# Start-value credits for the adjacency-count semaphores, and removal of loop-head waits in the attention loop

A Trainium2 kernel in raw Bass, reviewed for correctness before it was run.

## The reference

~~~python
import numpy as np
import jax
import jax.numpy as jnp
def _softmax(x, axis=-1):
    return jax.nn.softmax(x, axis=axis)
def _gelu(x):
    return jax.nn.gelu(x, approximate=True)
def _silu(x):
    return jax.nn.silu(x)
def _sigmoid(x):
    return jax.nn.sigmoid(x)
def _layernorm(x, axis=-1, eps=1e-05):
    m = jnp.mean(x, axis=axis, keepdims=True)
    v = jnp.var(x, axis=axis, keepdims=True)
    return (x - m) / jnp.sqrt(v + eps)
def _scatter_add(tgt, idx, src, axis=0):
    return tgt.at[idx].add(src)
def _segment_sum(src, seg, n):
    return jax.ops.segment_sum(src, seg, n)
kernel_name = 'mk_gnn_ffn_d2_gnn_r8_b639d5'
def setup_inputs(seed: int=0):
    np.random.seed(seed)
    _w = jnp.asarray
    def _rec_inputs():
        import jax
        import jax.numpy as jnp
        _gk = jax.random.key(seed)
        x = -8.776e-05 + 1 * jax.random.normal(jax.random.fold_in(_gk, 1), (1250, 512), jnp.float32)
        src = jax.random.randint(jax.random.fold_in(_gk, 2), (20000,), 0, 1250, jnp.int32)
        dst = jax.random.randint(jax.random.fold_in(_gk, 3), (20000,), 0, 1250, jnp.int32)
        _o = jnp.argsort(dst, stable=True)
        src = src[_o]
        dst = dst[_o]
        return (x, src, dst)
    x, src, dst = _rec_inputs()
    def _L0_gnn_setup():
        import jax, jax.numpy as jnp
        import numpy as np
        N = 1250
        D = 512
        H = 4 * D
        E = 20000
        K = 8
        DELTA = D // K
        def _gcn_conv(x, W, b, src, dst, norm, n):
            msgs = x[src] * norm[:, None]
            agg = jax.ops.segment_sum(msgs, dst, num_segments=n)
            return agg @ W + b
        key = jax.random.key(seed)
        k0, k1, k2, k3, k4, k5 = jax.random.split(key, 6)
        x_all = jax.random.normal(k0, (N, D), dtype=jnp.float32)
        edge_index = jax.random.randint(k1, (2, E), 0, N, dtype=jnp.int64)
        s1 = 1.0 / np.sqrt(D)
        s2 = 1.0 / np.sqrt(H)
        W1 = jax.random.uniform(k2, (D, H), jnp.float32, -s1, s1)
        b1 = jnp.zeros((H,), jnp.float32)
        W2 = jax.random.uniform(k3, (H, D), jnp.float32, -s2, s2)
        b2 = jnp.zeros((D,), jnp.float32)
        return {'x_all': x_all, 'max_iter': 10, 'ix': 0, 'edge_index': edge_index, 'aug_loss': 0, 'W1': W1, 'b1': b1, 'W2': W2, 'b2': b2}
    _L0_gnn_all = _L0_gnn_setup()
    _L0_gnn_in = {k: v for k, v in _L0_gnn_all.items() if k in ('W1', 'b1', 'W2', 'b2')}
    del _L0_gnn_all
    def _L0_ffn_setup():
        import jax, jax.numpy as jnp
        import numpy as np
        B, S, D, H, E = (4, 256, 512, 8, 8)
        FF = 4 * D
        HD = D // H
        EPS = 1e-05
        def _layernorm(x, g, b):
            mu = jnp.mean(x, axis=-1, keepdims=True)
            var = jnp.mean((x - mu) ** 2, axis=-1, keepdims=True)
            return (x - mu) * jax.lax.rsqrt(var + EPS) * g + b
        key = jax.random.key(seed)
        ks = jax.random.split(key, 16)
        s = 0.02
        return {'x': jax.random.normal(ks[0], (B, S, D), dtype=jnp.float32), 'ln1_g': jnp.ones((D,), jnp.float32), 'ln1_b': jnp.zeros((D,), jnp.float32), 'Wq': jax.random.normal(ks[1], (D, D), jnp.float32) * s, 'bq': jnp.zeros((D,), jnp.float32), 'Wk': jax.random.normal(ks[2], (D, D), jnp.float32) * s, 'bk': jnp.zeros((D,), jnp.float32), 'Wv': jax.random.normal(ks[3], (D, D), jnp.float32) * s, 'bv': jnp.zeros((D,), jnp.float32), 'Wo': jax.random.normal(ks[4], (D, D), jnp.float32) * s, 'bo': jnp.zeros((D,), jnp.float32), 'gate_W': jax.random.normal(ks[5], (D, E), jnp.float32) * s, 'gate_b': jnp.zeros((E,), jnp.float32), 'W1': jax.random.normal(ks[6], (E, D, FF), jnp.float32) * s, 'b1': jnp.zeros((E, FF), jnp.float32), 'W2': jax.random.normal(ks[7], (E, FF, D), jnp.float32) * s, 'b2': jnp.zeros((E, D), jnp.float32)}
    _L0_ffn_all = _L0_ffn_setup()
    _L0_ffn_in = {k: v for k, v in _L0_ffn_all.items() if k in ('ln1_g', 'ln1_b', 'Wq', 'bq', 'Wk', 'bk', 'Wv', 'bv', 'Wo', 'bo', 'gate_W', 'gate_b', 'W1', 'b1', 'W2', 'b2')}
    del _L0_ffn_all
    def _L1_gnn_setup():
        import jax, jax.numpy as jnp
        import numpy as np
        N_NODES = 4096
        N_EDGES = 32768
        D = 512
        NUM_EXPERTS = 4
        TOP_K = 2
        LAYERS = 2
        key = jax.random.key(seed)
        ks = jax.random.split(key, 8)
        x = jax.random.normal(ks[0], (N_NODES, D), dtype=jnp.float32)
        edge_index = jax.random.randint(ks[1], (2, N_EDGES), 0, N_NODES, dtype=jnp.int64)
        s = 1.0 / np.sqrt(D)
        gate_W = jax.random.uniform(ks[2], (D, NUM_EXPERTS), jnp.float32, -s, s)
        gate_b = jax.random.uniform(ks[3], (NUM_EXPERTS,), jnp.float32, -s, s)
        Wl = jax.random.uniform(ks[4], (NUM_EXPERTS, LAYERS, D, D), jnp.float32, -s, s)
        bl = jax.random.uniform(ks[5], (NUM_EXPERTS, LAYERS, D), jnp.float32, -s, s)
        Wr = jax.random.uniform(ks[6], (NUM_EXPERTS, LAYERS, D, D), jnp.float32, -s, s)
        return {'x': x, 'gate_W': gate_W, 'gate_b': gate_b, 'Wl': Wl, 'bl': bl, 'Wr': Wr, 'edge_index': edge_index}
    _L1_gnn_all = _L1_gnn_setup()
    _L1_gnn_in = {k: v for k, v in _L1_gnn_all.items() if k in ('gate_W', 'gate_b', 'Wl', 'bl', 'Wr')}
    del _L1_gnn_all
    def _L1_ffn_setup():
        import jax, jax.numpy as jnp
        import numpy as np
        B, S, D, F, E = (8, 512, 512, 256, 8)
        INIT_LAMBDA = 0.2
        LN_EPS = 1e-05
        LN_MERGE = 0.03
        key = jax.random.key(seed)
        ks = jax.random.split(key, 12)
        n = lambda k, shp, s=1.0: jax.random.normal(k, shp, dtype=jnp.float32) * s
        return {'hidden_states': n(ks[0], (B, S, D)), 'gfc1_w': n(ks[1], (D, D), 0.01), 'gfc1_b': jnp.zeros((D,), jnp.float32), 'gfc2_w': n(ks[2], (E, D), 0.01), 'gfc2_b': jnp.full((E,), INIT_LAMBDA, dtype=jnp.float32), 'W1': n(ks[3], (F, D), 0.02), 'b1': jnp.zeros((F,), jnp.float32), 'W2': n(ks[4], (D, F), 0.02), 'b2': jnp.zeros((D,), jnp.float32), 'ln_g': jnp.ones((D,), jnp.float32), 'ln_b': jnp.zeros((D,), jnp.float32), 'tv_W1': n(ks[5], (E, F, D), 0.02), 'tv_b1': n(ks[6], (E, F), 0.02), 'tv_W2': n(ks[7], (E, D, F), 0.02), 'tv_b2': n(ks[8], (E, D), 0.02), 'tv_ln_g': n(ks[9], (E, D), 0.02), 'tv_ln_b': n(ks[10], (E, D), 0.02)}
    _L1_ffn_all = _L1_ffn_setup()
    _L1_ffn_in = {k: v for k, v in _L1_ffn_all.items() if k in ('gfc1_w', 'gfc1_b', 'gfc2_w', 'gfc2_b', 'W1', 'b1', 'W2', 'b2', 'ln_g', 'ln_b', 'tv_W1', 'tv_b1', 'tv_W2', 'tv_b2', 'tv_ln_g', 'tv_ln_b')}
    del _L1_ffn_all
    return {'x': x, 'src': src, 'dst': dst, 'L0_gnn_W1': _L0_gnn_in['W1'], 'L0_gnn_b1': _L0_gnn_in['b1'], 'L0_gnn_W2': _L0_gnn_in['W2'], 'L0_gnn_b2': _L0_gnn_in['b2'], 'L0_ffn_ln1_g': _L0_ffn_in['ln1_g'], 'L0_ffn_ln1_b': _L0_ffn_in['ln1_b'], 'L0_ffn_Wq': _L0_ffn_in['Wq'], 'L0_ffn_bq': _L0_ffn_in['bq'], 'L0_ffn_Wk': _L0_ffn_in['Wk'], 'L0_ffn_bk': _L0_ffn_in['bk'], 'L0_ffn_Wv': _L0_ffn_in['Wv'], 'L0_ffn_bv': _L0_ffn_in['bv'], 'L0_ffn_Wo': _L0_ffn_in['Wo'], 'L0_ffn_bo': _L0_ffn_in['bo'], 'L0_ffn_gate_W': _L0_ffn_in['gate_W'], 'L0_ffn_gate_b': _L0_ffn_in['gate_b'], 'L0_ffn_W1': _L0_ffn_in['W1'], 'L0_ffn_b1': _L0_ffn_in['b1'], 'L0_ffn_W2': _L0_ffn_in['W2'], 'L0_ffn_b2': _L0_ffn_in['b2'], 'L1_gnn_gate_W': _L1_gnn_in['gate_W'], 'L1_gnn_gate_b': _L1_gnn_in['gate_b'], 'L1_gnn_Wl': _L1_gnn_in['Wl'], 'L1_gnn_bl': _L1_gnn_in['bl'], 'L1_gnn_Wr': _L1_gnn_in['Wr'], 'L1_ffn_gfc1_w': _L1_ffn_in['gfc1_w'], 'L1_ffn_gfc1_b': _L1_ffn_in['gfc1_b'], 'L1_ffn_gfc2_w': _L1_ffn_in['gfc2_w'], 'L1_ffn_gfc2_b': _L1_ffn_in['gfc2_b'], 'L1_ffn_W1': _L1_ffn_in['W1'], 'L1_ffn_b1': _L1_ffn_in['b1'], 'L1_ffn_W2': _L1_ffn_in['W2'], 'L1_ffn_b2': _L1_ffn_in['b2'], 'L1_ffn_ln_g': _L1_ffn_in['ln_g'], 'L1_ffn_ln_b': _L1_ffn_in['ln_b'], 'L1_ffn_tv_W1': _L1_ffn_in['tv_W1'], 'L1_ffn_tv_b1': _L1_ffn_in['tv_b1'], 'L1_ffn_tv_W2': _L1_ffn_in['tv_W2'], 'L1_ffn_tv_b2': _L1_ffn_in['tv_b2'], 'L1_ffn_tv_ln_g': _L1_ffn_in['tv_ln_g'], 'L1_ffn_tv_ln_b': _L1_ffn_in['tv_ln_b']}
def reference(x, src, dst, L0_gnn_W1, L0_gnn_b1, L0_gnn_W2, L0_gnn_b2, L0_ffn_ln1_g, L0_ffn_ln1_b, L0_ffn_Wq, L0_ffn_bq, L0_ffn_Wk, L0_ffn_bk, L0_ffn_Wv, L0_ffn_bv, L0_ffn_Wo, L0_ffn_bo, L0_ffn_gate_W, L0_ffn_gate_b, L0_ffn_W1, L0_ffn_b1, L0_ffn_W2, L0_ffn_b2, L1_gnn_gate_W, L1_gnn_gate_b, L1_gnn_Wl, L1_gnn_bl, L1_gnn_Wr, L1_ffn_gfc1_w, L1_ffn_gfc1_b, L1_ffn_gfc2_w, L1_ffn_gfc2_b, L1_ffn_W1, L1_ffn_b1, L1_ffn_W2, L1_ffn_b2, L1_ffn_ln_g, L1_ffn_ln_b, L1_ffn_tv_W1, L1_ffn_tv_b1, L1_ffn_tv_W2, L1_ffn_tv_b2, L1_ffn_tv_ln_g, L1_ffn_tv_ln_b):
    import jax
    import jax.numpy as jnp
    def _L0_gnn_ref(x_all, max_iter, ix, edge_index, aug_loss, W1, b1, W2, b2):
        import jax, jax.numpy as jnp
        import numpy as np
        N = 1250
        D = 512
        H = 4 * D
        E = 20000
        K = 8
        DELTA = D // K
        def _gcn_conv(x, W, b, src, dst, norm, n):
            msgs = x[src] * norm[:, None]
            agg = jax.ops.segment_sum(msgs, dst, num_segments=n)
            return agg @ W + b
        n = x_all.shape[0]
        loop = jnp.arange(n, dtype=edge_index.dtype)
        src = jnp.concatenate([edge_index[0], loop])
        dst = jnp.concatenate([edge_index[1], loop])
        deg = jax.ops.segment_sum(jnp.ones_like(src, dtype=x_all.dtype), dst, num_segments=n)
        dinv = jnp.where(deg > 0, jax.lax.rsqrt(deg), 0.0)
        norm = dinv[src] * dinv[dst]
        x = _gcn_conv(x_all, W1, b1, src, dst, norm, n)
        z = jax.nn.relu(x)
        z = _gcn_conv(z, W2, b2, src, dst, norm, n)
        zk = z.reshape(n, K, DELTA)
        nrm = jnp.sqrt(jnp.sum(zk * zk, axis=2, keepdims=True))
        zk = zk / jnp.maximum(nrm, 1e-12)
        return zk.reshape(n, D)
    def _L0_ffn_ref(x, ln1_g, ln1_b, Wq, bq, Wk, bk, Wv, bv, Wo, bo, gate_W, gate_b, W1, b1, W2, b2):
        import jax, jax.numpy as jnp
        import numpy as np
        B, S, D, H, E = (4, 256, 512, 8, 8)
        FF = 4 * D
        HD = D // H
        EPS = 1e-05
        def _layernorm(x, g, b):
            mu = jnp.mean(x, axis=-1, keepdims=True)
            var = jnp.mean((x - mu) ** 2, axis=-1, keepdims=True)
            return (x - mu) * jax.lax.rsqrt(var + EPS) * g + b
        b, s, d = x.shape
        q = (x @ Wq + bq).reshape(b, s, H, HD)
        k = (x @ Wk + bk).reshape(b, s, H, HD)
        v = (x @ Wv + bv).reshape(b, s, H, HD)
        scores = jnp.einsum('bqhd,bkhd->bhqk', q, k) / jnp.sqrt(jnp.float32(HD))
        attn = jax.nn.softmax(scores, axis=-1)
        o = jnp.einsum('bhqk,bkhd->bqhd', attn, v).reshape(b, s, d) @ Wo + bo
        h = _layernorm(x + o, ln1_g, ln1_b)
        t = h.reshape(b * s, d)
        probs = jax.nn.softmax(t @ gate_W + gate_b, axis=-1)
        idx = jnp.argmax(probs, axis=-1)
        gw = jnp.max(probs, axis=-1)
        hid = jax.nn.gelu(jnp.einsum('nd,edf->enf', t, W1) + b1[:, None, :])
        out_all = jnp.einsum('enf,efd->end', hid, W2) + b2[:, None, :]
        onehot = jax.nn.one_hot(idx, E, dtype=t.dtype)
        out = jnp.einsum('ne,end->nd', onehot, out_all)
        out = out * gw[:, None]
        return out.reshape(b, s, d)
    def _L1_gnn_ref(x, gate_W, gate_b, Wl, bl, Wr, edge_index):
        import jax, jax.numpy as jnp
        import numpy as np
        N_NODES = 4096
        N_EDGES = 32768
        D = 512
        NUM_EXPERTS = 4
        TOP_K = 2
        LAYERS = 2
        n = x.shape[0]
        src, dst = (edge_index[0], edge_index[1])
        gates = jax.nn.softmax(x @ gate_W + gate_b, axis=-1)
        top_v, top_i = jax.lax.top_k(gates, TOP_K)
        deg = jax.ops.segment_sum(jnp.ones((src.shape[0],), x.dtype), dst, num_segments=n)
        inv_deg = jnp.where(deg > 0, 1.0 / jnp.maximum(deg, 1.0), 0.0)[:, None]
        def sage_conv(h, W_l, b_l, W_r):
            aggr = jax.ops.segment_sum(h[src], dst, num_segments=n) * inv_deg
            return aggr @ W_l + b_l + h @ W_r
        expert_outs = []
        for e in range(NUM_EXPERTS):
            h = x
            for l in range(LAYERS):
                h = sage_conv(h, Wl[e, l], bl[e, l], Wr[e, l])
                h = jax.nn.relu(h)
            expert_outs.append(h)
        expert_outputs = jnp.stack(expert_outs, axis=1)
        sel = jnp.take_along_axis(expert_outputs, top_i[:, :, None], axis=1)
        out = jnp.sum(sel * top_v[:, :, None], axis=1)
        return out
    def _L1_ffn_ref(hidden_states, gfc1_w, gfc1_b, gfc2_w, gfc2_b, W1, b1, W2, b2, ln_g, ln_b, tv_W1, tv_b1, tv_W2, tv_b2, tv_ln_g, tv_ln_b):
        import jax, jax.numpy as jnp
        import numpy as np
        B, S, D, F, E = (8, 512, 512, 256, 8)
        INIT_LAMBDA = 0.2
        LN_EPS = 1e-05
        LN_MERGE = 0.03
        x = hidden_states
        gh = jax.nn.relu(jnp.einsum('bsd,hd->bsh', x, gfc1_w) + gfc1_b)
        g = (jnp.einsum('bsh,eh->bse', gh, gfc2_w) + gfc2_b).mean(axis=1)
        W1m = W1 + jnp.einsum('be,efd->bfd', g, tv_W1)
        b1m = b1 + g @ tv_b1
        W2m = W2 + jnp.einsum('be,edf->bdf', g, tv_W2)
        b2m = b2 + g @ tv_b2
        lng = ln_g + LN_MERGE * (tv_ln_g - ln_g).sum(axis=0)
        lnb = ln_b + LN_MERGE * (tv_ln_b - ln_b).sum(axis=0)
        h = jax.nn.relu(jnp.einsum('bsd,bfd->bsf', x, W1m) + b1m[:, None, :])
        out = jnp.einsum('bsf,bdf->bsd', h, W2m) + b2m[:, None, :]
        res = x + out
        mu = res.mean(axis=-1, keepdims=True)
        var = res.var(axis=-1, keepdims=True)
        return (res - mu) * jax.lax.rsqrt(var + LN_EPS) * lng + lnb
    edge_index = jnp.stack([src, dst])
    x = x + _L0_gnn_ref(_layernorm(x, axis=-1), 10, 0, edge_index, 0, L0_gnn_W1, L0_gnn_b1, L0_gnn_W2, L0_gnn_b2)
    x = x + _L0_ffn_ref(_layernorm(x, axis=-1)[None], L0_ffn_ln1_g, L0_ffn_ln1_b, L0_ffn_Wq, L0_ffn_bq, L0_ffn_Wk, L0_ffn_bk, L0_ffn_Wv, L0_ffn_bv, L0_ffn_Wo, L0_ffn_bo, L0_ffn_gate_W, L0_ffn_gate_b, L0_ffn_W1, L0_ffn_b1, L0_ffn_W2, L0_ffn_b2)[0]
    x = x + _L1_gnn_ref(_layernorm(x, axis=-1), L1_gnn_gate_W, L1_gnn_gate_b, L1_gnn_Wl, L1_gnn_bl, L1_gnn_Wr, edge_index)
    x = x + _L1_ffn_ref(_layernorm(x, axis=-1)[None], L1_ffn_gfc1_w, L1_ffn_gfc1_b, L1_ffn_gfc2_w, L1_ffn_gfc2_b, L1_ffn_W1, L1_ffn_b1, L1_ffn_W2, L1_ffn_b2, L1_ffn_ln_g, L1_ffn_ln_b, L1_ffn_tv_W1, L1_ffn_tv_b1, L1_ffn_tv_W2, L1_ffn_tv_b2, L1_ffn_tv_ln_g, L1_ffn_tv_ln_b)[0]
    return x
_drawn_inputs = setup_inputs
def setup_inputs(seed=0):
    import zlib
    import numpy as np
    out = dict(_drawn_inputs(seed))
    spreads = {'L0_gnn_b1': (0.0, 0.1),
     'L0_gnn_b2': (0.0, 0.1),
     'L0_ffn_ln1_g': (1.0, 0.2),
     'L0_ffn_ln1_b': (0.0, 0.44),
     'L0_ffn_bq': (0.0, 0.8),
     'L0_ffn_bk': (0.0, 2.0),
     'L0_ffn_bv': (0.0, 0.696),
     'L0_ffn_bo': (0.0, 1.281),
     'L0_ffn_gate_b': (0.0, 0.1),
     'L0_ffn_b1': (0.0, 0.611),
     'L0_ffn_b2': (0.0, 0.322),
     'L1_ffn_gfc1_b': (0.0, 0.8),
     'L1_ffn_gfc2_b': (0.20000000298023224, 0.6),
     'L1_ffn_b1': (0.0, 0.684),
     'L1_ffn_b2': (0.0, 0.366),
     'L1_ffn_ln_g': (1.0, 0.2),
     'L1_ffn_ln_b': (0.0, 0.1)}
    factors = {'L0_gnn_W1': 3.156,
     'L0_ffn_Wq': 8.0,
     'L0_ffn_Wk': 8.0,
     'L0_ffn_Wv': 7.21,
     'L0_ffn_Wo': 4.757,
     'L1_gnn_gate_b': 4.861,
     'L1_gnn_bl': 5.734,
     'L1_ffn_gfc1_w': 8.0,
     'L1_ffn_gfc2_w': 8.0,
     'L1_ffn_tv_b1': 8.0,
     'L1_ffn_tv_b2': 8.0,
     'L1_ffn_tv_ln_g': 48.037,
     'L1_ffn_tv_ln_b': 52.376}
    for name, (base, spread) in spreads.items():
        noise = np.random.default_rng([zlib.crc32(name.encode()), seed]).standard_normal(out[name].shape)
        drawn = base * np.exp(spread * noise) if base else spread * noise
        out[name] = jnp.asarray(drawn.astype(out[name].dtype))
    for name, factor in factors.items():
        out[name] = (out[name] * factor).astype(out[name].dtype)
    return out
~~~

## The kernel before

This version passed the check below.

Parts that the change does not touch are left out, as marked.

~~~python
from contextlib import ExitStack
import concourse.bass as bass
from concourse import mybir
F32 = mybir.dt.float32
F32R = mybir.dt.float32r
F16 = mybir.dt.float16
I32 = mybir.dt.int32
ALU = mybir.AluOpType
ACT = mybir.ActivationFunctionType
AX = mybir.AxisListType.X
N = 1250
NE = 20000
P = 125
NT = N // P
D = 512
KD = D // 128
FF = 2048
KF = FF // 128
HEADS, HD = 8, 64
EXPERTS = 8
SAGE = 4
MF = 256
KM = MF // 128
EPS = 1e-5
CHUNKS = [(0, 500), (500, 500), (1000, 250)]
TILES_OF = [range(0, 4), range(4, 8), range(8, 10)]
HALF = N // 2
FIELD = 4096.0
GROUP = 32
GROUPS = NE // P // GROUP
PACKED = HALF // P
DCH = 418
NDC = 3
NPAD = DCH * NDC
SLOTS = 8
# ... lines 36 to 52 left out
def program(nc, t, out, spill, stop=None):
    U = UnitPlan([
# ... lines 55 to 78 left out
    with ctx:
        def sem(name):
            return ctx.enter_context(nc.semaphore(name))
        PS = ctx.enter_context(nc.psum_tensor("PS", [128, 8, 512], F32))
        BASE = 16512
        TOP = 229344
# ... lines 85 to 118 left out
        XS, _ = at("XS", [P, NT, D], F32, 6144)
# ... lines 120 to 132 left out
        ohd, e0 = at("ohd", [P, SLOTS, DCH], F16, e0)
        cnt, e0 = at("cnt", [P, PACKED, DCH], I32, e0)
        assert e0 <= o2, (e0, o2)
        W1, o3 = at("W1", [128, KD, FF], F32, o2)
        ZF, _ = at("ZF", [P, NT, D], F32, o2)
        b2bc, _ = at("b2bc", [P, D], F32, o2 + 20480)
        W2, o4 = at("W2", [128, KF, D], F32, o3)
        x0, _ = at("x0", [P, NT, D], F32, o3)
        cnthi, _ = at("cnthi", [P, PACKED, DCH], I32, o2)
        cntlo, _ = at("cntlo", [P, PACKED, DCH], I32, o2 + 8384)
        zT, o5 = at("zT", [128, KF, 250], F32, o4)
        zsq, _ = at("zsq", [P, 2, D], F32, o4)
# ... lines 145 to 149 left out
        OT, _ = at("OT", [128, KD, N], F32, o)
# ... lines 151 to 177 left out
        XN3, o = at("XN3", [P, NT, D], F32, o)
        o = max(o, o6)
        HH, o = at("HH", [P, NT, D], F32R, o)
        HL, o = at("HL", [P, NT, D], F32R, o)
# ... lines 182 to 214 left out
        names = """unit_ready taken_by_vector taken_by_scalar vector_step scalar_step
            edges_in x_in w1_in w2_in l0b_in xback_in qkvw_in attnb_in wo_in gate_in moeb_in
            w1e_in0 w1e_in1 w2e_in0 w2e_in1 spilled unspilled gate2_in sl_in0 sl_in1 g1_in merge_in tv_in0 tv_in1 tv_in2 tv_in3
            out_stored iota_done ident_done adj_zero onehot_slots onehots_ready counts_by_scalar
            counts_by_vector fields_read adj_ready degree_root dinv_ready
            moments_ready std_ready norm_ready split_hi split_lo h2_hi znorm_sq znorm_sum znorm_root x_ready
            staged_by_vector staged_by_scalar scores_ready rowmax_ready exp_done pt_ready pt_by_vector pt_by_scalar
            pv_ready pv_taken gate_max gate_exp gates_ready wexpT_ready
            bias_added relu_done h1_ready relu2_done row3_ready ghm_ready gate_bc w_merged tail_ready
            const_ready tv_used resid_ready edges_staged bias_staged""".split()
        S = {n: sem(n) for n in names}
# ... lines 226 to 233 left out
        SAGE_V = U.at["sage"][3].count("V")
# ... lines 235 to 301 left out
            for dst, v in ((g2T, rows(t["L1_ffn_gfc2_w"])), (g2bbc, bcast(t["L1_ffn_gfc2_b"], 128)),
                           (g2bcol, t["L1_ffn_gfc2_b"].rearrange("(e a) -> e a", a=1)),
                           (W1m, rows(t["L1_ffn_W1"])), (W2m, rows(t["L1_ffn_W2"])), (m1b, t["L1_ffn_b1"]),
                           (tvb1, t["L1_ffn_tv_b1"]), (tvb2, t["L1_ffn_tv_b2"]), (tvg, t["L1_ffn_tv_ln_g"]),
                           (tvb, t["L1_ffn_tv_ln_b"]), (m2bc, bcast(t["L1_ffn_b2"])),
                           (mgbc, bcast(t["L1_ffn_ln_g"])), (mbbc, bcast(t["L1_ffn_ln_b"]))):
                sp.dma_start(dst[:], v).then_inc(S["merge_in"], 16)
            for n in range(2 * EXPERTS):
                e, second = n // 2, n % 2
                if n >= 4:
                    sp.wait_ge(S["tv_used"], n - 3)
                v = t["L1_ffn_tv_W2"][e] if second else t["L1_ffn_tv_W1"][e]
                k = KM if second else KD
                sp.dma_start(tv[:, n % 4].rearrange("p (k n) -> p k n", k=k), rows(v)).then_inc(S[f"tv_in{n % 4}"], 16)
            n = 0
            for i in range(NT):
                sp.wait_ge(S["tail_ready"], i + 1)
                sp.dma_start(tiles(out)[:, i], XN4[:, i]).then_inc(S["out_stored"], 16)
            sp.wait_ge(S["out_stored"], 16 * NT)
        @block.gpsimd
        def _(pool):
            pool.iota(iota[:], [[1, NPAD]], base=0, channel_multiplier=0, allow_small_or_imprecise_dtypes=True).then_inc(S["iota_done"], 1)
            pool.iota(idx8[:], [[-1, EXPERTS]], base=EXPERTS, channel_multiplier=0, allow_small_or_imprecise_dtypes=True).then_inc(S["iota_done"], 1)
            pool.memset(ident[:], 0.0).then_inc(S["ident_done"], 1)
            pool.memset(onesr[:].bitcast(F32), 1.0).then_inc(S["ident_done"], 1)
            pool.memset(eps[:], EPS).then_inc(S["ident_done"], 1)
            pool.wait_ge(S["ident_done"], 3)
            pool.affine_select(out=ident[:], in_=ident[:], compare_op=ALU.not_equal, fill=1.0, base=0,
                               pattern=[[-1, 128]], channel_multiplier=1).then_inc(S["ident_done"], 1)
            pool.memset(AT[:].bitcast(F32), 0.0).then_inc(S["adj_zero"], 1)
            pool.wait_ge(S["attnb_in"], 64)
            ready(pool, "xt1", NT - 1)
            for i in range(NT):
                pool.tensor_tensor(XN[:, i], XN[:, i], bobc[:], ALU.add).then_inc(S["resid_ready"], 1)
        def pt_out_scalar(act, b, i):
            act.wait_ge(S["pt_ready"], b * 60 + (3 * i + 2))
            act.wait_ge(S["pv_ready"], b * 20 + max(0, i - 1))
            act.activation(PT[:, i % 2, 4:8, :], PS[0:P, 4 + (3 * i + 1) % 3, 0:500].rearrange("p (k n) -> p k n", n=P),
                           ACT.Copy).then_inc(S["pt_by_scalar"], 1)
        @block.scalar
        def _(act):
            TV, TA = S["taken_by_vector"], S["taken_by_scalar"]
            def root(k):
                act.wait_ge(S["moments_ready"], NT * (k + 1))
                if k:
                    act.wait_ge(S["std_ready"], k)
                act.activation(std[:], mv[:, :, 1], ACT.Sqrt, bias=eps[0:P, :]).then_inc(S["std_ready"], 1)
            act.wait_ge(S["ident_done"], 4)
            root(0)
            with act.Fori(0, GROUPS) as g:
                for j in range(NDC):
                    act.wait_ge(S["onehot_slots"], g * (NDC * GROUP) + (SLOTS + (j + 1) * GROUP))
                    act.wait_ge(S["fields_read"], g * NDC + j)
                    for r in range(3):
                        ins = act.activation(cnt[:, r], PS[0:P, r, 0:DCH], ACT.Copy)
                    ins.then_inc(S["counts_by_scalar"], 1)
            for k in range(3):
                ready(act, "degree", k)
                act.activation(rowbc[:, k * DCH:(k + 1) * DCH], bank("degree", k)[:, 0:DCH], ACT.Sqrt).then_inc(TA, 1)
            ready(act, "degree", 3)
            act.activation(dcol[:], bank("degree", 3)[0:P, 0:2 * NT].rearrange("p (t a) -> p t a", a=2)[:, :, 0], ACT.Sqrt).then_inc(TA, 1)
            for i in range(NT):
                act.wait_ge(S["norm_ready"], i + 1)
                act.activation(XH[:, i], XS[:, i], ACT.Copy).then_inc(S["split_hi"], 1)
            act.wait_ge(S["l0b_in"], 64)
            for c in range(5):
                for f in range(1, KF, 2):
                    k = 18 * c + f
                    ready(act, "gcn", k)
                    act.activation(zT[:, f], bank("gcn", k)[:, 0:250], ACT.Relu, bias=l0b1[:, f:f + 1]).then_inc(TA, 1)
                for i in range(2):
                    k, tt = 18 * c + KF + i, 2 * c + i
                    ready(act, "gcn", k)
                    act.activation(XH[:, tt], bank("gcn", k)[0:P, :], ACT.Copy, scale=dcol[:, tt:tt + 1]).then_inc(S["h2_hi"], 1)
            for i in range(NT):
                taken(act, "agg2", i + 1)
                if i >= 2:
                    act.wait_ge(S["znorm_sum"], i - 1)
                act.activation(zsq[:, i % 2], ZF[:, i], ACT.Square).then_inc(S["znorm_sq"], 1)
            act.wait_ge(S["znorm_sum"], NT)
            act.activation(znr[:], znr[:], ACT.Sqrt).then_inc(S["znorm_root"], 1)
            root(1)
            def transposed(name, dst, stride=P):
                for i in range(1, NT, 2):
                    ready(act, name, i)
                    act.activation(dst[:, :, i * P:(i + 1) * P], bank(name, i)[:, 0:KD * P].rearrange("p (k n) -> p k n", k=KD),
                                   ACT.Copy).then_inc(TA, 1)
            transposed("xt1", XNT)
            for n in range(1, 24, 2):
                f, c = (n % 12) // 3, n % 3
                lo, w = CHUNKS[c]
                ready(act, "qkv", n)
                if n < 12:
                    act.wait_ge(S["const_ready"], 1)
                    act.activation(qT[:, f, lo:lo + w], bank("qkv", n)[:, 0:w], ACT.Identity, bias=bq[:, f:f + 1], scale=-0.125).then_inc(TA, 1)
                else:
                    act.activation(kT[:, f, lo:lo + w], bank("qkv", n)[:, 0:w], ACT.Identity, bias=bk[:, f:f + 1]).then_inc(TA, 1)
            with act.Fori(0, HEADS // 2) as b:
                act.wait_ge(S["pv_ready"], b * 20)
                taken(act, "qkv", U.size("qkv"))
                for hh in range(2):
                    act.activation(ks[:, hh:hh + 1], kT[64 * hh:64 * hh + 64, bass.ds(b, 1)], ACT.Copy).then_inc(S["staged_by_scalar"], 1)
                for i in range(20):
                    act.wait_ge(S["rowmax_ready"], b * 20 + (i + 1))
                    act.wait_ge(S["pt_ready"], b * 60 + max(0, 3 * (i - 1)))
                    for k, (lo, w) in enumerate(CHUNKS):
                        act.activation(Pr[:, i % 2, lo:lo + w], PS[0:P, (3 * i + k) % 4, 0:w], ACT.Exp, bias=smb[:, i % 2:i % 2 + 1],
                                       scale=-1.0, accum_out=sms[:, i % 2, k:k + 1]).then_inc(S["exp_done"], 1)
                    if i:
                        pt_out_scalar(act, b, i - 1)
                pt_out_scalar(act, b, 19)
            transposed("ot", OT)
            root(2)
            transposed("ht", XNT)
            act.wait_ge(S["gate_max"], 1)
            act.activation(ga[:], ga[:], ACT.Exp).then_inc(S["gate_exp"], 1)
            with act.Fori(0, EXPERTS) as e:
                u = 0
                act.wait_ge(TA, U.taken("moe", 0, e)[1])
                act.wait_ge(S["gates_ready"], 1)
                act.activation(b1c[:], b1e[:, bass.ds(e, 1)].rearrange("p a k -> p (a k)"), ACT.Copy).then_inc(S["bias_staged"], 1)
                act.wait_ge(S["bias_staged"], e + 1)
                for c, (lo, w) in enumerate(CHUNKS):
                    for f in range(KF):
                        ready(act, "moe", u, e)
                        act.activation(hid[:, f, 0:w], bank("moe", u)[:, 0:w], ACT.Gelu_apprx_tanh, bias=b1c[:, f:f + 1]).then_inc(TA, 1)
                        u += 1
                    u += len(TILES_OF[c])
            root(3)
            transposed("xt2", XNT3)
            for i in range(NT):
                act.wait_ge(S["norm_ready"], 3 * NT + i + 1)
                act.activation(HH[:, i], XN3[:, i], ACT.Copy).then_inc(S["split_hi"], 1)
            act.wait_ge(S["gate_max"], 2)
            act.activation(ga[:, :, 0:SAGE], ga[:, :, 0:SAGE], ACT.Exp).then_inc(S["gate_exp"], 1)
# ... lines 437 to 466 left out
        def _(dve):
            TV, TA = S["taken_by_vector"], S["taken_by_scalar"]
            steps = [0]
            def did(ins):
                ins.then_inc(S["vector_step"], 1)
                steps[0] += 1
                return steps[0]
            def own(n, extra=0):
                dve.wait_ge(S["vector_step"], extra + n)
            def moments(i, src):
                own(did(dve.bn_stats(bnst[:, i], src)))
                dve.bn_aggr(mv[:, i], bnst[:, i]).then_inc(S["moments_ready"], 1)
            def inverse(k):
                dve.wait_ge(S["std_ready"], k + 1)
                own(did(dve.reciprocal(rstd[:], std[:])))
            def normalized(i, dst, src):
                return dve.tensor_scalar(dst, src, mv[:, i, 0:1], rstd[:, i:i + 1], ALU.subtract, ALU.mult)
            dve.wait_ge(S["edges_in"], 32)
            did(dve.tensor_copy(srcf[:], srci[:]))
            own(did(dve.tensor_copy(dstf[:], dsti[:])))
            own(did(dve.tensor_scalar(srcq[:], srcf[:], float(HALF), None, ALU.is_ge)))
            did(dve.tensor_scalar(srcw[:], srcq[:], FIELD - 1.0, 1.0, ALU.mult, ALU.add))
            own(did(dve.scalar_tensor_tensor(out=srcf[:], in0=srcq[:], scalar=-float(HALF), in1=srcf[:], op0=ALU.mult, op1=ALU.add)))
            dve.wait_ge(S["x_in"], 16)
            for i in range(NT):
                moments(i, x0[:, i])
            dve.wait_ge(S["iota_done"], 2)
            dve.wait_ge(S["adj_zero"], 1)
            dve.memset(ohs[:], 0.0).then_inc(S["onehot_slots"], SLOTS)
            def field(n, j, part):
                cols = slice(j * DCH, (j + 1) * DCH)
                if part == 0:
                    dve.wait_ge(S["counts_by_scalar"], n)
                    dve.wait_ge(S["counts_by_vector"], n)
                    dve.tensor_scalar(cnthi[:], cnt[:], 12, None, ALU.arith_shift_right)
                elif part == 1:
                    dve.tensor_scalar(cntlo[:], cnt[:], 4095, None, ALU.bitwise_and).then_inc(S["fields_read"], 1)
                elif part == 2:
                    dve.wait_ge(S["fields_read"], n)
                    dve.tensor_tensor(AT[:, PACKED:NT, cols], AT[:, PACKED:NT, cols].bitcast(F32), cnthi[:], ALU.add)
                else:
                    dve.tensor_tensor(AT[:, 0:PACKED, cols], AT[:, 0:PACKED, cols].bitcast(F32), cntlo[:], ALU.add)
            def counts(n):
                dve.wait_ge(S["onehot_slots"], n * GROUP + SLOTS)
                for r in range(3, PACKED):
                    ins = dve.tensor_copy(cnt[:, r], PS[0:P, r, 0:DCH])
                ins.then_inc(S["counts_by_vector"], 1)
            def onehots(g, first):
                cols = bass.ds(g * GROUP, GROUP)
                if not first:
                    dve.wait_ge(S["onehots_ready"], g * (NDC * GROUP))
                for m, v in enumerate((srcf, srcw, dstf)):
                    ins = dve.tensor_copy(edge[:, m], v[:, cols])
                ins.then_inc(S["edges_staged"], 1)
                dve.wait_ge(S["edges_staged"], g + 1)
                for j in range(NDC):
                    n = g * NDC + j
                    for c in range(GROUP):
                        dve.wait_ge(S["onehot_slots"], g * (NDC * GROUP) + (j * GROUP + c + 1))
                        dve.tensor_scalar(ohs[:, c % SLOTS], iota[:, 0:HALF], edge[:, 0, c:c + 1], edge[:, 1, c:c + 1], ALU.is_equal, ALU.mult)
                        dve.tensor_scalar(ohd[:, c % SLOTS], iota[:, j * DCH:(j + 1) * DCH], edge[:, 2, c:c + 1], None, ALU.is_equal).then_inc(S["onehots_ready"], 1)
                        if first and j == 0:
                            continue
                        if c == SLOTS - 1:
                            counts(n)
                        if c in (8, 12, 16, 20):
                            field(n, (j - 1) % NDC, (c - 8) // 4)
            onehots(0, True)
            with dve.Fori(1, GROUPS) as g:
                onehots(g, False)
            counts(NDC * GROUPS)
            for part in range(4):
                field(NDC * GROUPS, NDC - 1, part)
            dve.wait_ge(S["ident_done"], 4)
            own(did(dve.tensor_copy(identr[:], ident[:])))
# ... lines 542 to 562 left out
            for c in range(5):
                for f in range(0, KF, 2):
                    k = 18 * c + f
                    ready(dve, "gcn", k)
                    dve.tensor_scalar(zT[:, f], bank("gcn", k)[:, 0:250], l0b1[:, f:f + 1], 0.0, ALU.add, ALU.max).then_inc(TV, 1)
                for i in range(2):
                    k, tt = 18 * c + KF + i, 2 * c + i
# ... lines 570 to 583 left out
            dve.wait_ge(S["znorm_root"], 1)
            own(did(dve.tensor_scalar(znr[:], znr[:], 1e-12, None, ALU.max)))
            own(did(dve.reciprocal(znr[:], znr[:])))
            for i in range(NT):
# ... lines 588 to 612 left out
                    dve.tensor_scalar(kT[:, f, lo:lo + w], bank("qkv", n)[:, 0:w], bk[:, f:f + 1], None, ALU.add).then_inc(TV, 1)
            dve.wait_ge(S["attnb_in"], 64)
            for i in range(NT):
                ready(dve, "qkv", 24 + i)
                dve.tensor_tensor(V[:, i], bank("qkv", 24 + i)[0:P, :], bvbc[:], ALU.add).then_inc(TV, 1)
            per = 60
            with dve.Fori(0, HEADS // 2) as b:
                base = steps[0]
                taken(dve, "qkv", U.size("qkv"))
                for hh in range(2):
                    dve.tensor_copy(qs[:, hh:hh + 1], qT[64 * hh:64 * hh + 64, bass.ds(b, 1)]).then_inc(S["staged_by_vector"], 1)
                def rowmax(i):
                    for k, (lo, w) in enumerate(CHUNKS):
                        dve.wait_ge(S["scores_ready"], b * 60 + (3 * i + k + 1))
                        ins = dve.tensor_reduce(smm[:, i % 2, k:k + 1], PS[0:P, (3 * i + k) % 4, 0:w], AX, ALU.min)
                    own(did(ins), b * per)
                    dve.scalar_tensor_tensor(out=smb[:, i % 2:i % 2 + 1], in0=smm[:, i % 2, 0:1], scalar=smm[:, i % 2, 1:2],
                                             in1=smm[:, i % 2, 2:3], op0=ALU.min, op1=ALU.min).then_inc(S["rowmax_ready"], 1)
                def weighted(i):
                    hh, tt = i // NT, i % NT
                    dve.wait_ge(S["pv_ready"], b * 20 + (i + 1))
                    dve.tensor_scalar(O[:, tt, bass.ds(b * 128 + hh * 64, 64)], PS[0:P, 7, 64 * (i % 2):64 * (i % 2) + 64],
                                      smr[:, i % 2:i % 2 + 1], None, ALU.mult).then_inc(S["pv_taken"], 1)
                rowmax(0)
                for i in range(20):
                    if i < 19:
                        rowmax(i + 1)
                    for k in (0, 2):
                        nb = 4 if k == 0 else 2
                        dve.wait_ge(S["pt_ready"], b * 60 + (3 * i + k + 1))
                        dve.wait_ge(S["pv_ready"], b * 20 + max(0, i - 1))
                        dve.tensor_copy(PT[:, i % 2, 4 * k:4 * k + nb, :], PS[0:P, 4 + (3 * i + k) % 3, 0:nb * P].rearrange("p (k n) -> p k n", n=P)).then_inc(S["pt_by_vector"], 1)
                    if i:
                        weighted(i - 1)
                    dve.wait_ge(S["exp_done"], b * 60 + 3 * i + 3)
                    own(did(dve.scalar_tensor_tensor(out=smr[:, 2 + i % 2:3 + i % 2], in0=sms[:, i % 2, 0:1], scalar=sms[:, i % 2, 1:2],
                                                     in1=sms[:, i % 2, 2:3], op0=ALU.add, op1=ALU.add)), b * per)
                    own(did(dve.reciprocal(smr[:, i % 2:i % 2 + 1], smr[:, 2 + i % 2:3 + i % 2])), b * per)
                weighted(19)
                assert steps[0] - base == per
            steps[0] = base + per * (HEADS // 2)
            transposed("ot", OT)
            dve.wait_ge(S["resid_ready"], NT)
            for i in range(NT):
                ready(dve, "wo", i)
                dve.tensor_tensor(XN[:, i], bank("wo", i)[0:P, :], XN[:, i], ALU.add).then_inc(TV, 1)
                dve.wait_ge(TV, U.taken("wo", i + 1)[0])
                moments(i, XN[:, i])
            inverse(2)
            for i in range(NT):
                n1 = did(normalized(i, XN[:, i], XN[:, i]))
            own(n1)
            for i in range(NT):
                n1 = did(dve.tensor_tensor(XN[:, i], XN[:, i], lngbc[:], ALU.mult))
            own(n1)
            for i in range(NT):
                dve.tensor_tensor(XN[:, i], XN[:, i], lnbbc[:], ALU.add).then_inc(S["norm_ready"], 1)
            transposed("ht", XNT)
            def over_experts(v, n):
                return v.rearrange("p (t a) -> p t a", a=1).to_broadcast([P, NT, n])
            def first_hot(hot, src, top, n):
                own(did(dve.tensor_reduce(top, src, AX, ALU.max)))
                own(did(dve.tensor_tensor(hot, src, over_experts(top, n), ALU.is_equal)))
                order = idx8[:, 0:n].rearrange("p (a e) -> p a e", a=1).to_broadcast([P, NT, n])
                own(did(dve.tensor_tensor(hot, hot, order, ALU.mult)))
                own(did(dve.tensor_reduce(gs[:, 3], hot, AX, ALU.max)))
                own(did(dve.tensor_tensor(hot, hot, over_experts(gs[:, 3], n), ALU.is_equal)))
            def probabilities(name, bias, n, time):
# ... lines 681 to 684 left out
                dve.wait_ge(TV, U.taken(name, 1)[0])
                own(did(dve.tensor_reduce(gs[:, 0], g, AX, ALU.max)))
                dve.tensor_tensor(g, g, over_experts(gs[:, 0], n), ALU.subtract).then_inc(S["gate_max"], 1)
                dve.wait_ge(S["gate_exp"], time)
# ... lines 689 to 736 left out
            for k in range(3):
                ready(dve, "degree2", k)
                r = rowbc3[:, k * DCH:(k + 1) * DCH]
                deg = bank("degree2", k)[:, 0:DCH]
                own(did(dve.tensor_scalar(r, deg, 1.0, None, ALU.max)))
                own(did(dve.reciprocal(r, r)))
                dve.scalar_tensor_tensor(out=r, in0=deg, scalar=1.0, in1=r, op0=ALU.min, op1=ALU.mult).then_inc(TV, 1)
# ... lines 744 to 749 left out
            with dve.Fori(0, SAGE) as e:
                dve.wait_ge(S["sl_in0"], e * 48 + 48)
                def low_part(i):
                    dve.wait_ge(S["relu_done"], e * NT + (i + 1))
                    dve.scalar_tensor_tensor(out=HL[:, i], in0=bank("sage", i)[0:P, :], scalar=0.0,
                                             in1=HH[:, i].bitcast(F32), op0=ALU.max, op1=ALU.subtract).then_inc(TV, 1)
                for i in range(NT):
                    ready(dve, "sage", i, e)
# ... lines 758 to 825 left out
                n1 = did(dve.tensor_tensor(XN4[:, i], XN4[:, i], mgbc[:], ALU.mult))
            own(n1)
            for i in range(NT):
                n1 = did(dve.tensor_tensor(XN4[:, i], XN4[:, i], mbbc[:], ALU.add))
            own(n1)
            for i in range(NT):
                dve.tensor_tensor(XN4[:, i], XN4[:, i], X[:, i], ALU.add).then_inc(S["tail_ready"], 1)
        @block.tensor
        def _(pe):
            UR = S["unit_ready"]
            def free(name, k, i=0):
                if k == 0:
                    taken(pe, name, 0, i)
                elif k >= 8:
                    taken(pe, name, k - 7, i)
            def product(dst, lhs, rhs):
                for n, (a, b) in enumerate(zip(lhs, rhs)):
                    ins = pe.matmul(dst, a, b, start=(n == 0), stop=(n == len(lhs) - 1))
                return ins
            def transposes(name, src, wait, base):
                for i in range(NT):
                    pe.wait_ge(S[wait], base + i + 1)
                    free(name, i)
                    for k in range(KD):
                        ins = pe.transpose(bank(name, i)[:, k * P:(k + 1) * P], src[:, i, k * 128:(k + 1) * 128], ident[0:P, 0:P])
                    ins.then_inc(UR, 1)
            def blocks(m, lo, w):
                return [m[:, k, lo:lo + w] for k in range(m.shape[1])]
            with pe.Fori(0, GROUPS) as g:
                for j in range(NDC):
                    pe.wait_ge(S["counts_by_scalar"], g * NDC + j)
                    for c in range(GROUP):
                        pe.wait_ge(S["onehots_ready"], g * (NDC * GROUP) + (j * GROUP + c + 1))
                        for r in range(PACKED):
                            if c == 0 and r == 3:
                                pe.wait_ge(S["counts_by_vector"], g * NDC + j)
                            ins = pe.matmul(PS[0:P, r, 0:DCH], ohs[:, c % SLOTS, r * P:(r + 1) * P], ohd[:, c % SLOTS],
                                            start=(c == 0), stop=(c == GROUP - 1))
                        ins.then_inc(S["onehot_slots"], 1)
            pe.wait_ge(S["adj_ready"], 1)
            for k in range(3):
                product(bank("degree", k)[:, 0:DCH], [onesr[0:P, :]] * NT, [AT[:, s, k * DCH:(k + 1) * DCH] for s in range(NT)]).then_inc(UR, 1)
            for i in range(NT):
                ins = product(bank("degree", 3)[0:P, 2 * i:2 * i + 2], [AT[:, s, i * P:(i + 1) * P] for s in range(NT)], [onesr[0:P, 0:2]] * NT)
            ins.then_inc(UR, 1)
            def aggregate(name, k0, hi, lo_, c, cols, i=0):
                lo, w = cols
                for f in range(KD):
                    free(name, k0 + f, i)
                    lhs = [h[:, s, f * 128:(f + 1) * 128] for h in (hi, lo_) for s in range(NT)]
                    rhs = [AT[:, s, lo:lo + w] for _ in range(2) for s in range(NT)]
                    product(bank(name, k0 + f)[:, 0:w], lhs, rhs).then_inc(UR, 1)
            pe.wait_ge(S["split_lo"], NT)
            for c in range(3):
                aggregate("agg1", KD * c, XH, XL, c, CHUNKS[c])
            pe.wait_ge(S["w1_in"], 16)
            taken(pe, "agg1", 12)
            for c in range(5):
                for f in range(KF):
                    k = 18 * c + f
                    free("gcn", k)
                    product(bank("gcn", k)[:, 0:250], blocks(W1, f * 128, 128), blocks(aggT, 250 * c, 250)).then_inc(UR, 1)
                pe.wait_ge(S["w2_in"], 16)
                taken(pe, "gcn", 18 * c + KF)
                for i in range(2):
                    k = 18 * c + KF + i
                    product(bank("gcn", k)[0:P, :], blocks(zT, i * P, P), blocks(W2, 0, D)).then_inc(UR, 1)
            taken(pe, "gcn", U.size("gcn"))
            for i in range(NT):
                free("agg2", i)
                product(bank("agg2", i)[0:P, :], [AT[:, s, i * P:(i + 1) * P] for _ in range(2) for s in range(NT)],
                        [h[:, s, :] for h in (XH, XL) for s in range(NT)]).then_inc(UR, 1)
            transposes("xt1", XN, "norm_ready", NT)
            taken(pe, "xt1", NT)
            pe.wait_ge(S["qkvw_in"], 48)
            for n in range(24):
                f, c = (n % 12) // 3, n % 3
                free("qkv", n)
                product(bank("qkv", n)[:, 0:CHUNKS[c][1]], blocks((Wq, Wk)[n // 12], f * 128, 128), blocks(XNT, *CHUNKS[c])).then_inc(UR, 1)
            for i in range(NT):
                free("qkv", 24 + i)
                product(bank("qkv", 24 + i)[0:P, :], blocks(XNT, i * P, P), blocks(Wv, 0, D)).then_inc(UR, 1)
            taken(pe, "qkv", U.size("qkv"))
            with pe.Fori(0, HEADS // 2) as b:
                pe.wait_ge(S["exp_done"], b * 60)
                pe.wait_ge(S["pv_taken"], b * 20)
                pe.wait_ge(S["pt_by_scalar"], b * 20)
                def scores(i):
                    hh, tt = i // NT, i % NT
                    pe.wait_ge(S["staged_by_vector"], b * 2 + (hh + 1))
                    pe.wait_ge(S["staged_by_scalar"], b * 2 + (hh + 1))
                    for k, (lo, w) in enumerate(CHUNKS):
                        n = 3 * i + k
                        if n >= 4:
                            pe.wait_ge(S["exp_done"], b * 60 + (n - 3))
                        pe.matmul(PS[0:P, n % 4, 0:w], qs[:, hh, tt * P:(tt + 1) * P], ks[:, hh, lo:lo + w], start=True, stop=True).then_inc(S["scores_ready"], 1)
                def transpose_p(i):
                    for k, (lo, w) in enumerate(CHUNKS):
                        pe.wait_ge(S["exp_done"], b * 60 + (3 * i + k + 1))
                        if i:
                            if k == 1:
                                pe.wait_ge(S["pt_by_scalar"], b * 20 + i)
                            else:
                                pe.wait_ge(S["pt_by_vector"], b * 40 + (2 * i - (1 if k == 0 else 0)))
                        for m in range(w // P):
                            ins = pe.transpose(PS[0:P, 4 + (3 * i + k) % 3, m * P:(m + 1) * P], Pr[:, i % 2, lo + m * P:lo + (m + 1) * P], ident[0:P, 0:P])
                        ins.then_inc(S["pt_ready"], 1)
                def values(i):
                    hh = i // NT
                    pe.wait_ge(S["pt_by_vector"], b * 40 + 2 * (i + 1))
                    pe.wait_ge(S["pt_by_scalar"], b * 20 + (i + 1))
                    pe.wait_ge(S["pv_taken"], b * 20 + i)
                    for s in range(NT):
                        ins = pe.matmul(PS[0:P, 7, 64 * (i % 2):64 * (i % 2) + 64], PT[:, i % 2, s, :], V[:, s, bass.ds(b * 128 + hh * 64, 64)],
                                        start=(s == 0), stop=(s == NT - 1))
                    ins.then_inc(S["pv_ready"], 1)
                scores(0)
                for i in range(20):
                    if i < 19:
                        scores(i + 1)
                    transpose_p(i)
                    if i:
                        values(i - 1)
                values(19)
            pe.wait_ge(S["pv_taken"], HEADS * NT)
            pe.wait_ge(S["pt_by_scalar"], HEADS * NT)
            transposes("ot", O, "pv_taken", HEADS * NT - NT)
            taken(pe, "ot", NT)
            pe.wait_ge(S["wo_in"], 16)
            for i in range(NT):
                free("wo", i)
                product(bank("wo", i)[0:P, :], blocks(OT, i * P, P), blocks(Wq, 0, D)).then_inc(UR, 1)
            transposes("ht", XN, "norm_ready", 2 * NT)
            taken(pe, "gate", 0)
            pe.wait_ge(S["gate_in"], 48)
            for i in range(NT):
                ins = product(bank("gate", 0)[0:P, EXPERTS * i:EXPERTS * (i + 1)], blocks(XNT, i * P, P), blocks(gW, 0, EXPERTS))
            ins.then_inc(UR, 1)
            pe.wait_ge(S["gates_ready"], 1)
            for c, r in enumerate(TILES_OF):
                for m, tt in enumerate(r):
                    ins = pe.transpose(bank("gate", 1 + c)[0:EXPERTS, m * P:(m + 1) * P], wexp[:, tt, :], ident[0:P, 0:P])
# ... lines 968 to 972 left out
            with pe.Fori(0, EXPERTS // 2) as e2:
                for s in range(2):
                    def e_free(k):
                        v, a = U.taken("moe", max(0, k - 7), 0)
                        nv, na = U.at["moe"][3].count("V"), U.at["moe"][3].count("A")
                        if k == 0 or k >= 8:
# ... lines 979 to 1058 left out
_IN = ["x", "src", "dst", "L0_gnn_W1", "L0_gnn_b1", "L0_gnn_W2", "L0_gnn_b2", "L0_ffn_ln1_g", "L0_ffn_ln1_b",
# ... lines 1060 to 1076 left out
def build(arrays):
    import concourse.bacc as bacc
    nc = bacc.Bacc("TRN2", target_bir_lowering=False, num_devices=1)
    t = {k: nc.dram_tensor(f"in_{k}", v.shape, mybir.dt.from_np(v.dtype), kind="ExternalInput").ap() for k, v in arrays.items()}
    out = nc.dram_tensor("out_0", (N, D), F32, kind="ExternalOutput").ap()
    spill = nc.dram_tensor("adjacency_spill", (P, NT, NPAD), F32, kind="Internal").ap()
# ... lines 1083 to 1091 left out
~~~

## The change

The change rids the hand-synchronised loops of waits that are satisfied at a semaphore value of zero. In the edge-count loop the Pool engine clears the count buffers and gives each of three semaphores one starting increment, so every wait there moves up by one. In the attention loop, waits that other handshakes already imply are dropped, and the per-tile waits are kept only from the tile where they begin to bind.

~~~diff
--- before.py
+++ after.py
@@ -328,15 +328,20 @@
             pool.wait_ge(S["ident_done"], 3)
             pool.affine_select(out=ident[:], in_=ident[:], compare_op=ALU.not_equal, fill=1.0, base=0,
                                pattern=[[-1, 128]], channel_multiplier=1).then_inc(S["ident_done"], 1)
             pool.memset(AT[:].bitcast(F32), 0.0).then_inc(S["adj_zero"], 1)
+            pool.wait_ge(S["adj_zero"], 1)
+            pool.memset(cnt[:, 0:3], 0).then_inc(S["counts_by_scalar"], 1)
+            pool.memset(cnt[:, 3:PACKED], 0).then_inc(S["counts_by_vector"], 1)
+            pool.memset(cntlo[:], 0).then_inc(S["fields_read"], 1)
             pool.wait_ge(S["attnb_in"], 64)
             ready(pool, "xt1", NT - 1)
             for i in range(NT):
                 pool.tensor_tensor(XN[:, i], XN[:, i], bobc[:], ALU.add).then_inc(S["resid_ready"], 1)
         def pt_out_scalar(act, b, i):
             act.wait_ge(S["pt_ready"], b * 60 + (3 * i + 2))
-            act.wait_ge(S["pv_ready"], b * 20 + max(0, i - 1))
+            if i >= 2:
+                act.wait_ge(S["pv_ready"], b * 20 + (i - 1))
             act.activation(PT[:, i % 2, 4:8, :], PS[0:P, 4 + (3 * i + 1) % 3, 0:500].rearrange("p (k n) -> p k n", n=P),
                            ACT.Copy).then_inc(S["pt_by_scalar"], 1)
         @block.scalar
         def _(act):
@@ -350,9 +355,9 @@
             root(0)
             with act.Fori(0, GROUPS) as g:
                 for j in range(NDC):
                     act.wait_ge(S["onehot_slots"], g * (NDC * GROUP) + (SLOTS + (j + 1) * GROUP))
-                    act.wait_ge(S["fields_read"], g * NDC + j)
+                    act.wait_ge(S["fields_read"], g * NDC + (j + 1))
                     for r in range(3):
                         ins = act.activation(cnt[:, r], PS[0:P, r, 0:DCH], ACT.Copy)
                     ins.then_inc(S["counts_by_scalar"], 1)
             for k in range(3):
@@ -396,15 +401,15 @@
                     act.activation(qT[:, f, lo:lo + w], bank("qkv", n)[:, 0:w], ACT.Identity, bias=bq[:, f:f + 1], scale=-0.125).then_inc(TA, 1)
                 else:
                     act.activation(kT[:, f, lo:lo + w], bank("qkv", n)[:, 0:w], ACT.Identity, bias=bk[:, f:f + 1]).then_inc(TA, 1)
             with act.Fori(0, HEADS // 2) as b:
-                act.wait_ge(S["pv_ready"], b * 20)
                 taken(act, "qkv", U.size("qkv"))
                 for hh in range(2):
                     act.activation(ks[:, hh:hh + 1], kT[64 * hh:64 * hh + 64, bass.ds(b, 1)], ACT.Copy).then_inc(S["staged_by_scalar"], 1)
                 for i in range(20):
                     act.wait_ge(S["rowmax_ready"], b * 20 + (i + 1))
-                    act.wait_ge(S["pt_ready"], b * 60 + max(0, 3 * (i - 1)))
+                    if i >= 2:
+                        act.wait_ge(S["pt_ready"], b * 60 + 3 * (i - 1))
                     for k, (lo, w) in enumerate(CHUNKS):
                         act.activation(Pr[:, i % 2, lo:lo + w], PS[0:P, (3 * i + k) % 4, 0:w], ACT.Exp, bias=smb[:, i % 2:i % 2 + 1],
                                        scale=-1.0, accum_out=sms[:, i % 2, k:k + 1]).then_inc(S["exp_done"], 1)
                     if i:
@@ -495,15 +500,15 @@
             dve.memset(ohs[:], 0.0).then_inc(S["onehot_slots"], SLOTS)
             def field(n, j, part):
                 cols = slice(j * DCH, (j + 1) * DCH)
                 if part == 0:
-                    dve.wait_ge(S["counts_by_scalar"], n)
-                    dve.wait_ge(S["counts_by_vector"], n)
+                    dve.wait_ge(S["counts_by_scalar"], n + 1)
+                    dve.wait_ge(S["counts_by_vector"], n + 1)
                     dve.tensor_scalar(cnthi[:], cnt[:], 12, None, ALU.arith_shift_right)
                 elif part == 1:
                     dve.tensor_scalar(cntlo[:], cnt[:], 4095, None, ALU.bitwise_and).then_inc(S["fields_read"], 1)
                 elif part == 2:
-                    dve.wait_ge(S["fields_read"], n)
+                    dve.wait_ge(S["fields_read"], n + 1)
                     dve.tensor_tensor(AT[:, PACKED:NT, cols], AT[:, PACKED:NT, cols].bitcast(F32), cnthi[:], ALU.add)
                 else:
                     dve.tensor_tensor(AT[:, 0:PACKED, cols], AT[:, 0:PACKED, cols].bitcast(F32), cntlo[:], ALU.add)
             def counts(n):
@@ -639,9 +644,10 @@
                         rowmax(i + 1)
                     for k in (0, 2):
                         nb = 4 if k == 0 else 2
                         dve.wait_ge(S["pt_ready"], b * 60 + (3 * i + k + 1))
-                        dve.wait_ge(S["pv_ready"], b * 20 + max(0, i - 1))
+                        if i >= 2:
+                            dve.wait_ge(S["pv_ready"], b * 20 + (i - 1))
                         dve.tensor_copy(PT[:, i % 2, 4 * k:4 * k + nb, :], PS[0:P, 4 + (3 * i + k) % 3, 0:nb * P].rearrange("p (k n) -> p k n", n=P)).then_inc(S["pt_by_vector"], 1)
                     if i:
                         weighted(i - 1)
                     dve.wait_ge(S["exp_done"], b * 60 + 3 * i + 3)
@@ -852,14 +858,14 @@
             def blocks(m, lo, w):
                 return [m[:, k, lo:lo + w] for k in range(m.shape[1])]
             with pe.Fori(0, GROUPS) as g:
                 for j in range(NDC):
-                    pe.wait_ge(S["counts_by_scalar"], g * NDC + j)
+                    pe.wait_ge(S["counts_by_scalar"], g * NDC + (j + 1))
                     for c in range(GROUP):
                         pe.wait_ge(S["onehots_ready"], g * (NDC * GROUP) + (j * GROUP + c + 1))
                         for r in range(PACKED):
                             if c == 0 and r == 3:
-                                pe.wait_ge(S["counts_by_vector"], g * NDC + j)
+                                pe.wait_ge(S["counts_by_vector"], g * NDC + (j + 1))
                             ins = pe.matmul(PS[0:P, r, 0:DCH], ohs[:, c % SLOTS, r * P:(r + 1) * P], ohd[:, c % SLOTS],
                                             start=(c == 0), stop=(c == GROUP - 1))
                         ins.then_inc(S["onehot_slots"], 1)
             pe.wait_ge(S["adj_ready"], 1)
@@ -906,11 +912,8 @@
                 free("qkv", 24 + i)
                 product(bank("qkv", 24 + i)[0:P, :], blocks(XNT, i * P, P), blocks(Wv, 0, D)).then_inc(UR, 1)
             taken(pe, "qkv", U.size("qkv"))
             with pe.Fori(0, HEADS // 2) as b:
-                pe.wait_ge(S["exp_done"], b * 60)
-                pe.wait_ge(S["pv_taken"], b * 20)
-                pe.wait_ge(S["pt_by_scalar"], b * 20)
                 def scores(i):
                     hh, tt = i // NT, i % NT
                     pe.wait_ge(S["staged_by_vector"], b * 2 + (hh + 1))
                     pe.wait_ge(S["staged_by_scalar"], b * 2 + (hh + 1))
@@ -933,9 +936,10 @@
                 def values(i):
                     hh = i // NT
                     pe.wait_ge(S["pt_by_vector"], b * 40 + 2 * (i + 1))
                     pe.wait_ge(S["pt_by_scalar"], b * 20 + (i + 1))
-                    pe.wait_ge(S["pv_taken"], b * 20 + i)
+                    if i:
+                        pe.wait_ge(S["pv_taken"], b * 20 + i)
                     for s in range(NT):
                         ins = pe.matmul(PS[0:P, 7, 64 * (i % 2):64 * (i % 2) + 64], PT[:, i % 2, s, :], V[:, s, bass.ds(b * 128 + hh * 64, 64)],
                                         start=(s == 0), stop=(s == NT - 1))
                     ins.then_inc(S["pv_ready"], 1)
~~~

## The check

The check is the build for the chip, then a run in the instruction-level simulator with its race detector on. The run must end, and the outputs must be finite and agree with the reference within bounds. The ways it can end:

A. it passes
B. a data race: two accesses to the same memory (SBUF, PSUM or DRAM) that nothing orders, a PSUM bank conflict among them
C. a semaphore race: a wait that different increments can meet, or an increment or clear that is not ordered with a wait and can change what the wait sees
D. deadlock or hang: instructions wait on each other for ever, whether the build finds the cycle, the simulator stops, or the run times out
E. NaN or inf turns up in an output or on the way
F. wrong values: finite, but they differ from the reference by more than the check allows
G. a read of memory that was never written or still holds another tile's data, or an access out of bounds
H. the build refuses the kernel: no space, an operand or instruction that the hardware rules do not allow, or a check of the builder such as low-precision accumulation
I. the chip stops the program with an error

## The review, before the run

Numbers used: GROUPS = 160/32 = 5, NDC = 3, so there are 15 chunks. Attention has four trips of 20 tiles.

**Count loop, values.** For chunk m = 3g+j, PE waits `counts_by_scalar` ≥ m+1, which is one Pool increment plus m from ScalarE. ScalarE waits `fields_read` ≥ m+1, which is Pool plus m from VectorE. `field(n, …)` handles chunk n-1 and waits n+1 on both count semaphores. The last call uses n = 15 and waits 16 = 1+15. All offsets agree, and the dependency graph is the old one shifted by one. Pool needs only its own earlier work before it pays the credits, so no cycle appears.

**Two engines on one semaphore.** This is the real novelty.
- `counts_by_scalar`: ScalarE first increments after `onehot_slots` ≥ 40. That needs 32 PE increments, and PE first waited for ≥ 1, which only Pool can supply.
- `counts_by_vector`: PE waits for ≥ 1 at `c == 0 and r == 3`. VectorE first increments in `counts(1)`, after `onehot_slots` ≥ 40.
- `fields_read`: VectorE first increments after `counts_by_scalar` ≥ 2. That includes a ScalarE increment made after its own wait for `fields_read` ≥ 1.

In each case Pool's increment precedes the other engine's first one, so no wait can be met by the wrong increment. `onehot_slots` already mixed a VectorE start credit with PE increments.

**New Pool writes.** `cnt[:, 0:3]` and `cnt[:, 3:PACKED]` are next written by ScalarE and VectorE behind the chains above. `cntlo` is rewritten by VectorE only after ScalarE has seen `fields_read` ≥ 1. `cntlo` spans o2+8384 to o2+16744, clear of `x0` at o2+32768. It shares bytes with `W1` and `ZF`, which are later users. `cnt` follows `ohd` and ends at or below o2. These memsets run earlier than the first writes did before, so an early user hidden in the omitted layout or DMA lines is the place that deserves least trust. A hidden wait on one of the shifted semaphores belongs to the same doubt. A `W1` load cannot sensibly be guarded by `fields_read`, because `cntlo` is still read after that increment.

**Attention, removed PE waits at the loop head.**
- `exp_done` ≥ 60b: `transpose_p(19)` of the previous trip already waited for (b-1)·60+60.
- `pt_by_scalar` ≥ 20b: `values(19)` already waited for (b-1)·20+20. It waited for all 40 `pt_by_vector` increments too, so banks 4–6 are free.
- `pv_taken` ≥ 20b protects bank 7 from `weighted(19)`. `scores(0)` waits `staged_by_vector` ≥ 2b+1, and that increment follows `weighted(19)` in VectorE order. `values(0)` also waits `pt_by_vector` ≥ 40b+2.

**Removed ScalarE waits.**
- `ks` is rewritten at trip start. Its last reader is `scores(19)`, which ScalarE knows to be finished through `rowmax_ready` ≥ 20 of that trip.
- `Pr` at tiles 0 and 1 was last read by transposes 18 and 19 of the old trip. ScalarE waits `rowmax_ready` ≥ 20b+1 or 20b+2. These follow `scores(0)` and `scores(1)` of this trip, which come after those transposes in PE order. This covers the third chunk of tile 19, which `pt_out_scalar(19)` does not wait for.
- `sms` is safe through the same `rowmax_ready`, because VectorE finished its old reads first.

**`PT` at i = 0 and 1.** ScalarE and VectorE both wait for this trip's `pt_ready`, raised by PE after the old `values(19)`. VectorE also waited for that product in `weighted(19)`.

These arguments use in-order completion within an engine. The Trainium skill's TensorE page states it for matmuls. The passing kernel relies on it elsewhere by attaching one increment to the last of several matmuls or copies.

**Other points.** In trip 0 the dropped waits were for ≥ 0 and did nothing. `values(i)` for i ≥ 1 keeps its `pv_taken` wait. The memsets write integer zero to an I32 SBUF tensor on Pool, with no PSUM operand. No arithmetic changes.

Chances: A 90%, B 4%, C 2%, D 1%, E 0.5%, F 1%, G 0.5%, H 0.5%, I 0.5%.

Forecast: A

## The result

The version passed the check.

## Which parts matter

Each of these was run through the same check:

- the change without its part at lines 332 to 338 (from `pool.wait_ge(S["attnb_in"], 64)`) of the kernel before: deadlocked ("DeadlockException: Deadlock detected! / simulate(): machine quiescent with 17 timeline(s) still parked — deadlock: /   core 0 I-10718: parked on SemWait { wait: SyncWait { sync_type: semaphore, id: 135, ant_name: Some("onehot_slots"), wait_mode: sem_ge_reg, wait_value: None, wait_reg: Some("Activation_tmp_382") }, receive_overhead_ns: 4 }")
- the change without its part at lines 406 to 500 (from `act.wait_ge(S["pt_ready"], b * 60 + max(0, 3 * (i - 1)))`) of the kernel before: failed with a data race ("RaceCondition: Single-core race (core 0) / READ(cnt_87) without proper synchronization with prior op WRITE(cnt_87) which is DVE instruction #1086, but this READ is only synchronized with DVE instructions through #1085. / Prior Instruction I-2306 : DVE TensorCopy wait:S[onehot_slots]>=488 out=[dt.int32@cnt_87_set+1254:[[2090, 125], [1, 418]]] in=[dt.float32@PS_set+1536:[[4096, 125], [1, 418]]] ")
- the change without its part at lines 910 to 937 (from `pe.wait_ge(S["exp_done"], b * 60)`) of the kernel before: passed the check

## Why

The changed version passed, so the task is to say what carries it.

**The starting credits.** For chunk 0, PE begins with `pe.wait_ge(S["counts_by_scalar"], g * NDC + (j + 1))`, a wait for 1, and only later raises `onehot_slots`. ScalarE begins each chunk with a wait on `onehot_slots`, 8 + 32 = 40 for chunk 0, and only later raises `counts_by_scalar`. The `ohs` memset supplies just 8. The Pool line `pool.memset(cnt[:, 0:3], 0).then_inc(S["counts_by_scalar"], 1)` is what lets PE start.

The run without lines 332 to 338 lost the Pool credits and deadlocked, with a wait on `onehot_slots` parked on an Activation register. The printed wait value is None, so chunk 0 is inferred from the code. That part also held the wait in `pt_out_scalar`; the deadlock says nothing about it.

**Two engines on one semaphore.** Each credit is ordered before the other engine's first increment.
- ScalarE's first `counts_by_scalar` increment needs `onehot_slots` at 40, which needs PE, which needed Pool's credit.
- VectorE's first `counts_by_vector` increment is in `counts(1)`, behind the same 40. PE waited for that credit at `c == 0 and r == 3`.
- VectorE's first `fields_read` increment follows a wait for `counts_by_scalar` at 2, hence a ScalarE increment made after `fields_read` reached 1.

The same chains order the Pool memsets before the first real writes to `cnt` and `cntlo`.

**The shifted waits.** `field` for chunk n-1 now waits for n + 1 on both count semaphores. The run without lines 406 to 500 put n back in part 0, along with ScalarE's old `pt_ready` wait in the attention loop, and raced on `cnt`. The earlier write named there waits for `onehot_slots` at 488 = 15·32 + 8, and its output starts at 1254 = 3·418. It is therefore the row 3 copy of `counts(NDC * GROUPS)`, the drain after the loop. With n = 15 and Pool's one credit, 14 vector counts satisfy the old wait, so the last copies are not covered.

Writer and reader are both VectorE. The Trainium skill's page on VectorE perf modes says that program order does not make a same-engine read after write safe.

The loop itself has another cover. Before `field` part 0 at c = 8 of chunk n, VectorE waits for `onehot_slots` at 32n + 9. That includes PE's first column of chunk n, issued after PE waited for n + 1 on both count semaphores. After the loop no such wait stands between the copies and `field`, so the shifted wait carries the order alone. This fits the race being reported there, though no run isolates it.

**The attention waits.** The PE head waits are implied by the previous trip or by a handshake of the present one. `transpose_p(19)` waited for all of its `exp_done`. `values(19)` waited for all of its `pt_by_scalar`. `weighted(19)` precedes the next `staged_by_vector` increment that `scores(0)` needs. The version passes without these waits. With the part from line 910 to 937 left out, which keeps them, it passes as well: under this check they are redundant, not harmful.

**Not settled.** Left out alone, not run: ScalarE's dropped `pv_ready` wait, the `if i >= 2` guards, and the shifts in ScalarE, in PE and in `field` part 2. Their safety rests on the pass of the whole and on the code argument. The pass found no conflict between the early `cntlo` memset and other users of those bytes, but the lines that guard those users are left out above.

## On a chip

No run on a chip is shown, so the pass leaves open whether the real engines keep the order that the code's semaphores express, and whether VectorE completes its instructions in order, on which the dropped `pv_taken` wait leans. The Pool credits rest on the Trainium skill's GPSIMD Engine Reference, which says that an instruction completes only when all eight cores are done; each of the three memsets carries its own increment.

## The review in hindsight

The forecast was right. The deciding steps were the numbers in "Count loop, values", above all "The last call uses n = 15 and waits 16 = 1+15", and the check under "Two engines on one semaphore" that each Pool credit comes before the other engine's first increment. The two failing runs bear out the first: without the credits the loop hangs, and without the shift in `field` part 0 the final chunk races.

One thing was left coarse. "All offsets agree" treats every shifted wait alike. It did not say that inside the loop the waits of `field` part 0 are already implied by VectorE's own wait on `onehot_slots`, while the call after the loop depends on n + 1 alone. The code showed this: only a `counts` call stands between the loop and that last `field`. The step-by-step case for the dropped PE head waits holds in the passing run.

## What to carry to other kernels

When a semaphore gets a starting credit, check for every wait on it whether it must shift, and recount the calls after the loop separately: a wait that other handshakes cover inside a loop can be the only order in the drain. Check that the credit is ordered before the first increment of the other engine, and that it arrives without needing anything the shifted waits hold back. Drop a loop-head wait only after naming the wait of the previous trip, or the handshake of this one, that implies it.
